# A change to a kernel

A Trainium2 kernel in raw Bass. Each change is traced through the code before it is run; then its result is given, and at the end why.

## The inputs

From the reference program:

~~~python
kernel_name = 'mk_seq_preln_d1_jaxref_r4_84cfb2'
~~~

The reference program's inputs, by name, type and shape:

~~~text
L0_attn_x: float32 [16, 512, 256]
L0_attn_qkv_w: float32 [256, 768]
L0_attn_qkv_b: float32 [768]
L0_attn_proj_w: float32 [256, 256]
L0_attn_proj_b: float32 [256]
L0_attn_norm1_g: float32 [256]
L0_attn_norm1_b: float32 [256]
L0_attn_norm2_g: float32 [256]
L0_attn_norm2_b: float32 [256]
L0_attn_fc1_w: float32 [256, 1024]
L0_attn_fc1_b: float32 [1024]
L0_attn_fc2_w: float32 [1024, 256]
L0_attn_fc2_b: float32 [256]
L0_ffn_alpha: float32 []
L0_ffn_w_gate: float32 [256, 8]
L0_ffn_b_gate: float32 [8]
L0_ffn_W1m: float32 [256, 1024]
L0_ffn_b1m: float32 [1024]
L0_ffn_W2m: float32 [1024, 256]
L0_ffn_b2m: float32 [256]
L0_ffn_W1e: float32 [8, 256, 1024]
L0_ffn_b1e: float32 [8, 1024]
L0_ffn_W2e: float32 [8, 1024, 256]
L0_ffn_b2e: float32 [8, 256]
~~~

## The kernel

This version passes the check below. Parts that the changes do not touch are left out, as marked.

~~~python
from contextlib import ExitStack
import concourse.bass as bass
from concourse import mybir
P = 128
EPS = 1e-5
N_POOL = 25
class Plan:
    def __init__(self):
        self.ops, self.count, self.per, self.stage, self.final = [], {}, {}, None, {}
    def op(self, engine, kind, index, make, waits=(), dma=False, apart=False):
        if kind is not None:
            self.per[kind] = self.per.get(kind, 0) + (16 if dma else 1)
            assert (kind, index) not in self.count, (kind, index)
            self.count[(kind, index)] = self.per[kind]
        self.ops.append((self.stage, engine, kind, make, list(waits), 16 if dma else 1, apart))
    def emit(self, name, engine, sems, row_of, last=False):
        for stage, eng, kind, make, waits, amount, apart in self.ops:
            if eng != name or stage not in row_of:
                continue
            row = row_of[stage]
            least = {}
            for w in waits:
# ... lines 23 to 28 left out
            for k, at in least.items():
                engine.wait_ge(sems[k], row * self.per[k] + at)
            if apart:
                engine.sem_inc(self.idle, 1)
# ... lines 33 to 36 left out
    def __init__(self, runs):
        self.runs = runs
def before(kind, index):
    return ((kind, index), Back(1))
def beside(kind, index):
    return ((kind, index), Back(-1))
def build(nc, x, qkv_w, qkv_b, proj_w, proj_b, g1, b1, g2, b2, fc1_w, fc1_b, fc2_w, fc2_b,
          alpha, w_gate, b_gate, W1m, b1m, W2m, b2m, W1e, b1e, W2e, b2e, out):
    f32, f32r, u32 = mybir.dt.float32, mybir.dt.float32r, mybir.dt.uint32
    ALU, ACT, AX = mybir.AluOpType, mybir.ActivationFunctionType, mybir.AxisListType
    ROWS, T, D = x.shape
    HID = fc1_w.shape[1]
    E = w_gate.shape[1]
    KD, KH, NT = D // P, HID // P, T // P
    HD, RAD = 16, 7
    HS = 4
    QB = P // HS
    NB = T // QB
    KW = 48
    G = 2
    UB = NB // 2
    NP_ = UB // 2
    LEFT = 8
    ZW = LEFT + T + 26
    NCH = 3 * KH
    NX = 2 * KH
    RING = 4
    with ExitStack() as ctx:
        def sb(name, shape, dt=f32):
            return ctx.enter_context(nc.sbuf_tensor(name, shape, dt))
        def pair(name, shape):
            return [sb(f"{name}_hi", shape, f32r), sb(f"{name}_lo", shape, f32r)]
# ... lines 69 to 74 left out
        CW = KD * P + D
# ... lines 76 to 79 left out
        sx = sb("sx", [P, NT, D])
# ... lines 81 to 85 left out
        qm = sb("qm", [P, 2, UB, HS * QB])
        kb = sb("kb", [P, 2, UB, G * KW])
        vb = sb("vb", [P, NB // 2, KD * G, P])
        pr = sb("pr", [P, 2, 2, G, 4, 64])
# ... lines 90 to 93 left out
        hf = sb("hf", [P, 3, T])
        hr = pair("hr", [P, 2, T])
        ident = sb("ident", [P, P])
        band = sb("band", [P, KW])
        hmask = sb("hmask", [P, HS])
        gmask = sb("gmask", [P, G])
        one = sb("one", [1, 1])
        nil = sb("nil", [1, 1])
        ones = one[:, :].to_broadcast([1, P])
        keep = sb("keep", [P, 3])
        bv = sb("bv", [P, D])
        bproj = sb("bproj", [P, D])
        bfc2 = sb("bfc2", [P, D])
        b2all = sb("b2all", [E + 1, D])
        NSM = E * KH + 2 * KH + 2 * KD + 4 * KD
        small = pT[0:NSM, 0, 0, :]
        smallT = sb("smallT", [P, NSM])
        wg = sb("wg", [P, KD, E])
        bg = sb("bg", [1, E])
# ... lines 113 to 124 left out
        al = sb("al", [1, 2])
        NR = 3 * E + 3
        rrow = sb("rrow", [1, NR])
# ... lines 128 to 131 left out
        psB = ctx.enter_context(nc.psum_tensor("psB", [P, 4, 512], f32))
        psA = ctx.enter_context(nc.psum_tensor("psA", [P, 4, 512], f32))
        oE, oM = 0, E * KH
        oF = oM + KH
        oQK = oF + KH
# ... lines 137 to 139 left out
        op = p.op
        def three(eng, dst, a, b, start, stop):
            for n, (u, v) in enumerate(((0, 0), (0, 1), (1, 0))):
                last = eng.matmul(dst, a[u], b[v], start=start and n == 0, stop=stop and n == 2)
            return last
        freed = {b: None for b in range(4)}
        def use(bank, readers):
            freed[bank] = readers
        def bankwait(bank):
            return [(("bank", bank), Back(1))] if freed[bank] is None else list(freed[bank])
        def ffn_weights(n):
            s, e, m = n % RING, n // KH, n % KH
            def load1(sp, row, s=s, e=e, m=m):
                ex = regs[e]
                return sp.dma_start(raw[:, s, 0:KD * P].rearrange("p (k n) -> p k n", k=KD),
                                    W1e[bass.ds(ex, 1), :, m * P:(m + 1) * P].rearrange("a (k p) n -> p (a k) n", p=P))
            def load2(sp, row, s=s, e=e, m=m):
                ex = regs[e]
                return sp.dma_start(raw[:, s, KD * P:], W2e[bass.ds(ex, 1), m * P:(m + 1) * P, :].rearrange("a p n -> p (a n)"))
            free = [("w_hi", n - RING), ("w_lo", n - RING)] if n >= RING else [before("w_hi", NX - RING + n), before("w_lo", NX - RING + n)]
            op("sp", f"raw{s}", (n, 0), load1, free, dma=True)
            op("sp", f"raw{s}", (n, 1), load2, dma=True)
        def ffn_split(n):
            s = n % RING
            free = ("down", KH + n - RING) if n >= RING else before("down", NCH - RING + n)
            op("pool", "w_hi", n, lambda g, r, s=s: g.tensor_scalar(wx[0][:, s, :], raw[:, s, :], 1.0, 0.0, ALU.mult, ALU.add),
               [(f"raw{s}", (n, 1)), free], apart=True)
            op("pool", "w_lo", n, lambda g, r, s=s: g.tensor_tensor(wx[1][:, s, :], raw[:, s, :], wx[0][:, s, :].bitcast(f32), ALU.subtract),
               [("w_hi", n)])
        def chunk_weights(m):
            if m < KH:
                return ([[w[:, k, m * P:(m + 1) * P] for w in wm1] for k in range(KD)], [w[:, m, :] for w in wm2])
            s = (m - KH) % RING
            return ([[w[:, s, k * P:(k + 1) * P] for w in wx] for k in range(KD)], [w[:, s, KD * P:] for w in wx])
        def h_split(kinds, m, pos, fpos, up_key, src, func, bias, h_free, t_free):
            op("act", kinds[0], m, lambda a, r: a.activation(hf[:, fpos, :], src, func, bias=bias), [up_key] + t_free)
            op("act", kinds[1], m, lambda a, r: a.activation(hr[0][:, pos, :], hf[:, fpos, :], ACT.Copy),
               [(kinds[0], m)] + h_free)
            op("dve", kinds[2], m, lambda v, r: v.tensor_tensor(hr[1][:, pos, :], hf[:, fpos, :], hr[0][:, pos, :].bitcast(f32), ALU.subtract),
               [(kinds[1], m)])
        def ffn_up(m):
            w1, _ = chunk_weights(m)
            waits = [("z3_lo", 1)] if m == 0 else []
            if m >= KH:
                waits += [("w_lo", m - KH)]
            waits += [("gelu", m - 2)] if m >= 2 else [before("gelu", NCH - 2 + m)]
            def mm(pe, r, m=m):
                for k in range(KD):
                    last = three(pe, psB[:, m % 2, :], w1[k], [z[:, k, :] for z in z3], k == 0, k == KD - 1)
                return last
            op("pe", "up", m, mm, waits)
        SPLIT = 20
        TR3 = 32
        order = [("f", m) for m in range(SPLIT)] + [("m", m) for m in range(KH)] + [("f", m) for m in range(SPLIT, NCH)]
        def ring_free(q, depth, ffn_kind, mlp_kind):
            me, m = order[q]
            prev, n = order[q - depth]
            if me == "m":
                return [(mlp_kind, n)] if prev == "m" else [before(ffn_kind, n)]
            own = [(ffn_kind, m - depth)] if m >= depth else []
            if q < depth:
                return [before(ffn_kind, NCH - depth + q)]
            return [beside(mlp_kind, n)] + own if prev == "m" else [(ffn_kind, n)]
        def hidden_free(q):
            return ring_free(q, 2, "down", "mdown"), ring_free(q, 3, "h_lo", "mh_lo")
        def ffn_hidden(m, q):
            if m < KH:
                bias = smallT[:, oM + m:oM + m + 1]
            else:
                bias = b1x[:, (m - KH) // KH, m % KH:m % KH + 1]
            h_free, t_free = hidden_free(q)
            h_split(("gelu", "h_hi", "h_lo"), m, q % 2, q % 3, ("up", m), psB[:, m % 2, :], ACT.Gelu_apprx_tanh, bias,
                    h_free, t_free + ([("b1x", 1)] if m == KH else []))
        def ffn_down(m, q):
# ... lines 214 to 218 left out
            def mm(pe, r, j=j, m=m):
                for i in range(NT):
                    a = [h[:, q % 2, i * P:(i + 1) * P] for h in hr]
                    last = three(pe, psB[:, 2 + i // 2, (i % 2) * D:(i % 2 + 1) * D], a, w2,
                                 j == 0 and i % 2 == 0, j == KH - 1 and i % 2 == 1)
                return last
            op("pe", "down", m, mm, waits)
            if j == KH - 1:
                for h in range(2):
                    waits = [("down", m)] + ([("acc", (f - 1, h))] if f else [("acc0", 0)])
                    c = bc[:, 3 * E + f:3 * E + f + 1]
                    sl = acc[:, 2 * h:2 * h + 2, :].rearrange("p i n -> p (i n)")
                    op("dve", "acc", (f, h), lambda v, r, h=h, c=c, sl=sl: v.scalar_tensor_tensor(
                        sl, psB[:, 2 + h, :], c, sl, ALU.mult, ALU.add), waits)
        regs = {}
        def route_load():
            def load(sp, row):
                for e in range(2):
                    regs[e] = sp.value_load(idx[0:1, e:e + 1], min_val=0, max_val=E - 1)
            op("sp", None, None, lambda sp, row: load(sp, row), [("idx", 0)], apart=True)
        def route_bcast():
            b = 1
            def mm(pe, r):
                pe.matmul(psA[:, b, 0:NR], ones, rrow[:, :], start=True, stop=True)
                return pe.matmul(psA[0:E + 1, b, 256:257], rrow[:, 2 * E:3 * E + 1], one[:, :], start=True, stop=True)
            op("pe", "route1", 0, mm, [("rrow", 6), ("bank", b)])
            op("dve", "cb", 0, lambda v, r: v.tensor_copy(cb[:, :], psA[0:E + 1, b, 256:257]),
               [("route1", 0), before("route2", 0)])
            op("dve", "bc", 0, lambda v, r: v.tensor_copy(bc[:, :], psA[:, b, 0:NR]), [before("acc", (2, 1)), before("b1x", 1)])
        def route_b1():
            for k in range(2):
                op("dve", "b1t", k, lambda v, r, k=k: v.tensor_tensor(
                    b1t[:, :, :], smallT[:, oE:oE + E * KH].rearrange("p (e c) -> p c e", e=E),
                    bc[:, k * E:(k + 1) * E].unsqueeze(1).to_broadcast([P, KH, E]), ALU.mult),
                   [("bc", 0)] + ([("b1x", 0)] if k else []))
                op("dve", "b1x", k, lambda v, r, k=k: v.tensor_reduce(b1x[:, k, :], b1t[:, :, :], AX.X, ALU.add),
                   [("b1t", k), before("gelu", NCH - 1)])
        def route_bias():
            b = 1
            op("pe", "route2", 0, lambda pe, r: pe.matmul(psA[:, b, 0:D], cb[:, :].to_broadcast([E + 1, P]), b2all[:, :], start=True, stop=True),
               [("cb", 0), ("bc", 0)])
            op("dve", "acc0", 0, lambda v, r: v.tensor_tensor(
                acc[:, :, :], sx[:, :, :], psA[:, b, 0:D].unsqueeze(1).to_broadcast([P, NT, D]), ALU.add),
               [("route2", 0), before("store", 0), ("x2", 1)])
            use(b, [before("acc0", 0)])
        def norm_before(kind, i, n):
            return before(kind, (2, i) if i is not None else 2) if n == 1 else \
                (kind, (1 - n // 2, i) if i is not None else 1 - n // 2)
        def stats(n, src, ready):
            for i in range(NT):
                op("dve", "st", (n, i), lambda v, r, i=i: v.bn_stats(st[:, i, :], src[:, i, :]),
                   (ready[i] if i < len(ready) else []) + [norm_before("mv", i, n)])
            for i in range(NT):
                op("dve", "mv", (n, i), lambda v, r, i=i, n=n: v.bn_aggr(mv[:, n, i, :], st[:, i, :]),
                   [("st", (n, i))] + ([before("rstd", n)] if i == 0 else []), apart=True)
        def power(n, adds, free):
            w = len(adds) * NT
            at = (0, 2 * NT, 3 * NT)[n]
            for j, (a_, b_) in enumerate(adds):
                op("pool", "vare", (n, j), lambda g, r, j=j, a_=a_, b_=b_: g.tensor_scalar(
                    ve[:, j * NT:(j + 1) * NT], mv[:, n, :, 1], a_, b_, ALU.mult, ALU.add),
                   [("mv", (n, NT - 1)), norm_before("rstd", None, n)], apart=True)
            op("pool", "rstd", n, lambda g, r: g.tensor_tensor(rs[:, at:at + w], ve[:, 0:w], mhalf[:, 0:w], ALU.pow),
               [("vare", (n, len(adds) - 1))] + free)
            return rs[:, at:at + w]
        def norm1_stats():
            stats(0, xin, [[("xload", 0)]])
        def norm1_power():
            power(0, [(1.0, EPS), (1.0 + EPS, EPS * EPS)], [("y", NT - 1)])
        def norm1_z():
            for i in range(NT):
                op("dve", "z", (0, i), lambda v, r, i=i: v.tensor_scalar(
                    tm[:, i, :], xin[:, i, :], mv[:, 0, i, 0:1], rs[:, NT + i:NT + i + 1], ALU.subtract, ALU.mult),
                   [("rstd", 0), ("tr3", 1)] if i == 0 else [])
        def first_norm1():
            for i in range(NT):
                op("dve", "st0", i, lambda v, r, i=i: v.bn_stats(st[:, i, :], xin[:, i, :]))
                op("dve", "mv0", i, lambda v, r, i=i: v.bn_aggr(mv[:, 0, i, :], st[:, i, :]), [("st0", i)], apart=True)
            for j, (a_, b_) in enumerate(((1.0, EPS), (1.0 + EPS, EPS * EPS))):
                op("pool", "vare0", j, lambda g, r, j=j, a_=a_, b_=b_: g.tensor_scalar(
                    ve[:, j * NT:(j + 1) * NT], mv[:, 0, :, 1], a_, b_, ALU.mult, ALU.add), [("mv0", NT - 1)], apart=True)
            op("pool", "rstd0", 0, lambda g, r: g.tensor_tensor(rs[:, 0:2 * NT], ve[:, :], mhalf[:, :], ALU.pow), [("vare0", 1)])
        def first_norm1_z():
            for i in range(NT):
                op("dve", "z0", i, lambda v, r, i=i: v.tensor_scalar(
                    tm[:, i, :], xin[:, i, :], mv[:, 0, i, 0:1], rs[:, NT + i:NT + i + 1], ALU.subtract, ALU.mult),
                   [("rstd0", 0)] if i == 0 else [])
            op("pe", None, None, lambda pe, r: None, [("z0", NT - 1)])
        def norm1_y():
            for i in range(NT):
                op("dve", "y", i, lambda v, r, i=i: v.tensor_scalar(
                    y[:, i, :], xin[:, i, :], mv[:, 0, i, 0:1], rs[:, i:i + 1], ALU.subtract, ALU.mult),
                   [before("sx", 0), before("rstd", 0)] if i == 0 else [])
            op("pool", "yb", 0, lambda g, r: g.tensor_tensor(
                y[:, :, :], y[:, :, :], bproj[:, :].unsqueeze(1).to_broadcast([P, NT, D]), ALU.add), [("y", NT - 1)])
        def transposes(kind, c, bank, waits):
            def mm(pe, r):
                for i in range(NT):
                    last = pe.transpose(psA[:, bank, i * P:(i + 1) * P], tm[:, i, c * P:(c + 1) * P], ident[:, :])
                return last
            op("pe", kind, c, mm, waits + bankwait(bank))
        def split_T(kind, c, bank, src_key, gain, bias, dst, off, free, banks_reader):
            op("act", kind + "_f", c, lambda a, r: a.activation(zf[c], psA[:, bank, :], ACT.Identity, bias=bias, scale=gain),
               [src_key, banks_reader])
            use(bank, [(kind + "_f", c)])
            op("act", kind + "_hi", c, lambda a, r: a.activation(dst[0][:, c, off:off + T], zf[c], ACT.Copy),
               [(kind + "_f", c)] + free)
            op("dve", kind + "_lo", c, lambda v, r: v.tensor_tensor(
                dst[1][:, c, off:off + T], zf[c], dst[0][:, c, off:off + T].bitcast(f32), ALU.subtract),
               [(kind + "_hi", c)])
        def split_plain(kind, c, bank, src_key, dst, off, free, accum=None):
            op("act", kind + "_hi", c, lambda a, r: a.activation(dst[0][:, c, off:off + T], psA[:, bank, :], ACT.Identity, accum_out=accum)
               if accum is not None else a.activation(dst[0][:, c, off:off + T], psA[:, bank, :], ACT.Identity),
               [src_key] + free)
            op("dve", kind + "_lo", c, lambda v, r: v.tensor_tensor(
                dst[1][:, c, off:off + T], psA[:, bank, :], dst[0][:, c, off:off + T].bitcast(f32), ALU.subtract),
               [(kind + "_hi", c)])
            use(bank, [(kind + "_lo", c)])
        def tr1(c):
            transposes("tr1", c, 2 + c, [before("z", (0, NT - 1))])
            zf_free = before("t2_lo", c)
            split_T("t1", c, 2 + c, ("tr1", c), smallT[:, oG1 + c:oG1 + c + 1], smallT[:, oB1 + c:oB1 + c + 1],
                    zT, LEFT, [before("mup", KH - 1)], zf_free)
        q_bank, k_bank = (3, 3), (0, 3)
        def project_qk(c, which, bank):
            col = which * D + c * P
            def mm(pe, r):
                for k in range(KD):
                    last = three(pe, psA[:, bank, :], [w[:, k, col:col + P] for w in wqkv],
                                 [z[:, k, LEFT:LEFT + T] for z in zT], k == 0, k == KD - 1)
                return last
            op("pe", "qk", (c, which), mm, [("t1_lo", 1)] + bankwait(bank))
        def keys(c):
            project_qk(c, 1, k_bank[c])
# ... lines 353 to 361 left out
                for g in range(G):
                    op("pool", "kb", (u, g), lambda e, r, th=th, g=g, win=win: e.tensor_scalar(
                        kb[:, th, :, g * KW:(g + 1) * KW], win, gmask[:, g:g + 1], None, ALU.mult),
                       [("kT", c), ("score", (u - 2, 1)) if c else before("score", (u + 2, 1))], apart=True)
        def queries(c):
            project_qk(c, 0, q_bank[c])
        def query_blocks(u):
            c, th = divmod(u, 2)
            for s in range(HS):
                op("dve", "qm", (u, s), lambda v, r, s=s: v.tensor_scalar(
                    qm[:, th, :, s * QB:(s + 1) * QB],
                    psA[:, q_bank[c], th * UB * QB:(th + 1) * UB * QB].rearrange("p (b q) -> p b q", q=QB),
                    smallT[:, oQK + c:oQK + c + 1], hmask[:, s:s + 1], ALU.add, ALU.mult),
                   [("qk", (c, 0)), ("score", (u - 2, 1)) if c else before("score", (u + 2, 1))])
            use(q_bank[c], [("qm", (u, HS - 1))])
        def zeros():
            op("pool", "zeros", 0, lambda g, r: g.memset(pr[:, :, :, :, :, :], 0.0))
            op("pool", "zeros", 1, lambda g, r: g.memset(vb[:, :, :, :], 0.0))
            op("dve", None, None, lambda v, r: None, [("zeros", 1)])
        def values(n):
            bank = 2
            def mm(pe, r):
                for j in range(2):
                    base = LEFT - RAD + (4 * n + j) * QB
                    for k in range(KD):
                        last = three(pe, psA[:, bank, j * D:(j + 1) * D], [z[:, k, base:base + P] for z in zT],
                                     [w[:, k, 2 * D:] for w in wqkv], k == 0, k == KD - 1)
                return last
            op("pe", "val", n, mm, [("t1_lo", 1)] + bankwait(bank))
            for j in range(2):
                i = 2 * n + j
                kc = 0 if i == 0 else 2 if i == NB // 2 - 1 else 1
                for s in range(2):
                    rows = slice(64 * s, 64 * s + 64)
                    op("dve", "vb", (i, s), lambda v, r, i=i, j=j, s=s, rows=rows, kc=kc: v.scalar_tensor_tensor(
                        vb[rows, i, :, 64 * s:64 * s + 64], bv[rows, :].rearrange("p (g n) -> p g n", n=64),
                        keep[rows, kc:kc + 1], psA[rows, bank, j * D:(j + 1) * D].rearrange("p (g n) -> p g n", n=64),
                        ALU.mult, ALU.add),
                       [("val", n), before("av", (3, 1))])
            use(bank, [("vb", (2 * n + 1, 1))])
        def place(j):
            return 2 * (j % 2) + j // 2
        def score(u, b0):
            th = u % 2
            for h in range(2):
                bank = b0 + h
                def mm(pe, r, h=h, bank=bank):
                    for j in range(4):
                        b = 4 * h + j
                        dst = psA[:, bank, 0:4 * G * KW].rearrange("p (g b k) -> p g b k", g=G, k=KW)[:, :, place(j), :]
                        last = pe.matmul(dst, qm[:, th, b, :], kb[:, th, b, :].rearrange("p (g k) -> p g k", g=G),
                                         start=True, stop=True)
                    return last
                op("pe", "score", (u, h), mm, [("qm", (u, HS - 1)), ("kb", (u, 1))] + bankwait(bank))
                op("dve", "masked", (u, h), lambda v, r, h=h, bank=bank: v.scalar_tensor_tensor(
                    pr[:, th, h, :, :, 0:KW].rearrange("p g b k -> p (g b) k"),
                    psA[:, bank, 0:4 * G * KW].rearrange("p (n k) -> p n k", k=KW), HD ** -0.5,
                    band[:, :].unsqueeze(1).to_broadcast([P, 4 * G, KW]), ALU.mult, ALU.add),
                   [("score", (u, h)), ("trp", (u - 2, 1)) if u >= 2 else before("trp", (u + 2, 1))])
                use(bank, [("masked", (u, h))])
        def unit_scores(u):
            return pr[:, u % 2, :, :, :, 0:KW].rearrange("p t g b k -> p (t g b) k")
        def shift(u):
            th, s = u % 2, unit_scores(u)
            op("dve", "smax", u, lambda v, r: v.tensor_reduce(smax[:, th, :], s, AX.X, ALU.max), [("masked", (u, 1))])
            op("dve", "shift", u, lambda v, r: v.tensor_tensor(
                s, s, smax[:, th, :].unsqueeze(2).to_broadcast([P, UB * G, KW]), ALU.subtract), [("smax", u)])
        def exp(u):
            s = unit_scores(u)
            op("act", "exp", u, lambda a, r: a.activation(s, s, ACT.Exp), [("shift", u)])
        def sums(u):
            th, s = u % 2, unit_scores(u)
            op("dve", "ssum", u, lambda v, r: v.tensor_reduce(smax[:, th, :], s, AX.X, ALU.add), [("exp", u)])
            op("dve", "rinv", u, lambda v, r: v.reciprocal(
                rinv[:, u, :, :, :].rearrange("p t g b -> p (t g b)"), smax[:, th, :]), [("ssum", u)])
        def probT(u, b0):
            th = u % 2
            for g in range(G):
                bank = b0 + g
                def mm(pe, r, g=g, bank=bank):
                    for j in range(NP_):
                        last = pe.transpose(psA[:, bank, j * P:(j + 1) * P], pr[:, th, j // 2, g, 2 * (j % 2):2 * (j % 2) + 2, :].rearrange("p b k -> p (b k)"), ident[:, :])
                    return last
                op("pe", "trp", (u, g), mm, [("exp", u)] + bankwait(bank))
                op("act", "pT", (u, g), lambda a, r, g=g, bank=bank: a.activation(
                    pT[:, g, :, :].rearrange("p j q -> p (j q)"), psA[:, bank, :], ACT.Copy),
                   [("trp", (u, g)), ("av", (u - 1, g)) if u else before("av", (3, g))])
                use(bank, [("pT", (u, g))])
        def attend(u, b0):
            c, th = divmod(u, 2)
            for g in range(G):
                bank = b0 + g
                def mm(pe, r, g=g, bank=bank):
                    for j in range(NP_):
                        last = pe.matmul(psA[:, bank, j * P:(j + 1) * P], pT[:, g, j, :],
                                         vb[:, th * NP_ + j, c * G + g, :], start=True, stop=True)
                    return last
                op("pe", "av", (u, g), mm, [("pT", (u, g)), ("vb", (th * NP_ + NP_ - 1, 1))] + bankwait(bank))
            for h in range(HS):
                for b in range(P // QB):
# ... lines 462 to 472 left out
        def attT(c, bank):
            transposes("trA", c, bank, [("att", (3, HS - 1, P // QB - 1))])
            split_plain("tA", c, bank, ("trA", c), zT, LEFT, [("val", NB // 4 - 1), ("qk", (1, 0))])
        def project(b0):
            for h in range(2):
                bank = b0 + h
                def mm(pe, r, h=h, bank=bank):
                    for j in range(2):
                        i = 2 * h + j
                        for k in range(KD):
                            last = three(pe, psA[:, bank, j * D:(j + 1) * D],
                                         [z[:, k, LEFT + i * P:LEFT + (i + 1) * P] for z in zT],
                                         [w[:, k, :] for w in wproj], k == 0, k == KD - 1)
                    return last
                op("pe", "proj", h, mm, [("tA_lo", 1)] + bankwait(bank))
                sl = y[:, 2 * h:2 * h + 2, :].rearrange("p i n -> p (i n)")
                op("dve", "x1", h, lambda v, r, bank=bank, sl=sl: v.tensor_tensor(sl, sl, psA[:, bank, :], ALU.add),
                   [("proj", h), ("yb", 0)])
                use(bank, [("x1", h)])
        def norm2_stats():
            stats(1, y, [[("x1", 0)], [], [("x1", 1)], []])
            power(1, [(1.0, EPS)], [before("z", (1, NT - 1))])
        def shortcut():
            op("pool", "sx", 0, lambda g, r: g.tensor_tensor(sx[:, :, :], xin[:, :, :], y[:, :, :], ALU.add),
               [("x1", 1), before("acc0", 0)])
            op("pool", "sxb", 0, lambda g, r: g.tensor_tensor(
                sx[:, :, :], sx[:, :, :], bfc2[:, :].unsqueeze(1).to_broadcast([P, NT, D]), ALU.add), [("sx", 0)])
        def norm2_apply():
            for i in range(NT):
                op("dve", "z", (1, i), lambda v, r, i=i: v.tensor_scalar(
                    tm[:, i, :], y[:, i, :], mv[:, 1, i, 0:1], rs[:, 2 * NT + i:2 * NT + i + 1], ALU.subtract, ALU.mult),
                   [("rstd", 1), ("trA", 1)] if i == 0 else [])
        def tr2(c, bank):
            transposes("tr2", c, bank, [("z", (1, NT - 1))])
            split_T("t2", c, bank, ("tr2", c), smallT[:, oG2 + c:oG2 + c + 1], smallT[:, oB2 + c:oB2 + c + 1],
                    zT, LEFT, [("proj", 1)], ("t1_lo", c))
        def mlp_up(m):
            def mm(pe, r):
                for k in range(KD):
                    last = three(pe, psA[:, m % 2, :], [w[:, k, m * P:(m + 1) * P] for w in wf1],
                                 [z[:, k, LEFT:LEFT + T] for z in zT], k == 0, k == KD - 1)
                return last
            op("pe", "mup", m, mm, [("t2_lo", 1)] + bankwait(m % 2))
            use(m % 2, [("mgelu", m)])
        def mlp_hidden(m, q):
            h_free, t_free = hidden_free(q)
            h_split(("mgelu", "mh_hi", "mh_lo"), m, q % 2, q % 3, ("mup", m), psA[:, m % 2, :], ACT.Gelu,
                    smallT[:, oF + m:oF + m + 1], h_free, t_free)
        def mlp_down(m, q):
            def mm(pe, r):
                for i in range(NT):
                    a = [h[:, q % 2, i * P:(i + 1) * P] for h in hr]
                    last = three(pe, psA[:, 2 + i // 2, (i % 2) * D:(i % 2 + 1) * D], a, [w[:, m, :] for w in wf2],
                                 m == 0 and i % 2 == 0, m == KH - 1 and i % 2 == 1)
                return last
            op("pe", "mdown", m, mm, [("mh_lo", m)] + (bankwait(2) + bankwait(3) if m == 0 else []))
            if m == KH - 1:
                for h in range(2):
# ... lines 531 to 534 left out
        def xload():
            op("sp", "xload", 0, lambda sp, r: sp.dma_start(
                xin[:, :, :], x[bass.ds((r + 1) % ROWS, 1), :, :].rearrange("a (i p) n -> p (a i) n", p=P)),
               [("sx", 0), ("y", NT - 1)], dma=True)
        def norm3_stats():
            stats(2, sx, [[("x2", 0)], [], [("x2", 1)], []])
            power(2, [(1.0, EPS)], [before("z", (2, NT - 1))])
        def norm3_apply():
            for i in range(NT):
                op("dve", "z", (2, i), lambda v, r, i=i: v.tensor_scalar(
                    tm[:, i, :], sx[:, i, :], mv[:, 2, i, 0:1], rs[:, 3 * NT + i:3 * NT + i + 1], ALU.subtract, ALU.mult),
                   [("rstd", 2), ("tr2", 1)] if i == 0 else [])
        def tr3(c, bank):
            transposes("tr3", c, bank, [("z", (2, NT - 1))])
            split_plain("z3", c, bank, ("tr3", c), z3, 0, [before("up", NCH - 1), before("router", 0)], msum[:, c:c + 1])
        def router(bank):
            def mm(pe, r):
                for k in range(KD):
                    last = pe.matmul(psA[0:1, bank, 0:E], msum[:, k:k + 1], wg[:, k, :], start=k == 0, stop=k == KD - 1)
                return last
            op("pe", "router", 0, mm, [("z3_hi", 1)] + bankwait(bank))
            use(bank, [("lg", 0)])
            op("dve", "lg", 0, lambda v, r: v.scalar_tensor_tensor(
                lg[:, :], psA[0:1, bank, 0:E], 1.0 / T, bg[:, :], ALU.mult, ALU.add), [("router", 0)])
            op("dve", "m8", 0, lambda v, r: v.max(m8[:, :], lg[:, :]), [("lg", 0)], apart=True)
            op("dve", "idx", 0, lambda v, r: v.max_index(idx[:, :], m8[:, :], lg[:, :]), [("m8", 0), before(f"raw{RING - 1}", (NX - 1, 1))], apart=True)
        def route_row():
            op("dve", "tw", 0, lambda v, r: v.tensor_tensor(tw[:, 0:1], m8[:, 0:1], m8[:, 1:2], ALU.subtract), [("m8", 0)])
            op("act", "tanh", 0, lambda a, r: a.activation(tw[:, 1:2], tw[:, 0:1], ACT.Tanh, scale=0.5), [("tw", 0)])
# ... lines 564 to 584 left out
        pieces.append((proj_w.rearrange("(k p) n -> p k n", p=P), [w[:, :, :] for w in wproj], KD))
        def first_layer(w, dst):
            v = w.rearrange("(k p) n -> p k n", p=P)
            for k in range(KD):
                for h in range(HID // CW):
                    c = slice(h * CW, (h + 1) * CW)
                    pieces.append((v[:, k, c], [d[:, k, c] for d in dst], None))
        def second_layer(w, dst):
            v = w.rearrange("(m p) n -> p m n", p=P)
            n = CW // D
            for m in range(0, KH, n):
                pieces.append((v[:, m:m + n, :], [d[:, m:m + n, :] for d in dst], n))
# ... lines 597 to 600 left out
        def raw_piece(n):
            _, dst, inner = pieces[n]
            width = 1
            for d in dst[0].shape[1:]:
                width *= d
            v = raw[:, n % RING, 0:width]
            return v.rearrange("p (k n) -> p k n", k=inner) if inner else v
        start_steps = []
        FIRST = 2 * KD
        def zero_pads():
            zeros()
        start_steps.append(zero_pads)
        def split_of(n):
            return ("p_lo" if n < FIRST else "g_lo", n)
        def weights(a, b):
            def f():
                for n in range(a, b):
                    s = n % RING
                    _, dst, _ = pieces[n]
                    op("sp", f"praw{s}", n, lambda sp, r, n=n: sp.dma_start(raw_piece(n), pieces[n][0]),
                       [split_of(n - RING)] if n >= RING else [], dma=True)
                    if n < FIRST:
                        op("act", "p_hi", n, lambda a, r, n=n, dst=dst: a.activation(dst[0], raw_piece(n), ACT.Copy), [(f"praw{s}", n)])
                        op("dve", "p_lo", n, lambda v, r, n=n, dst=dst: v.tensor_tensor(
                            dst[1], raw_piece(n), dst[0].bitcast(f32), ALU.subtract), [("p_hi", n)])
                    else:
                        op("pool", "g_hi", n, lambda g, r, n=n, dst=dst: g.tensor_scalar(
                            dst[0], raw_piece(n), 1.0, 0.0, ALU.mult, ALU.add), [(f"praw{s}", n)], apart=True)
                        op("pool", "g_lo", n, lambda g, r, n=n, dst=dst: g.tensor_tensor(
                            dst[1], raw_piece(n), dst[0].bitcast(f32), ALU.subtract), [("g_hi", n)])
            start_steps.append(f)
            return f
        def ready(n):
            def f():
                op("pe", None, None, lambda pe, r: None, [split_of(n - 1)])
            start_steps.append(f)
            return f
        def table(n, func):
            return lambda: op("act", "table", n, lambda a, r: a.activation(nil[:, :], one[:, :], func),
                              [("table", n - 1) if n else before("table", 2)])
        def both(f, *args):
            return lambda: [f(*a) for a in args]
        GELU_TANH = ACT.Gelu_apprx_tanh
        steps = {
            -1: [table(0, GELU_TANH), route_load],
            0: [both(tr1, (0,), (1,))],
            1: [route_row, ready(4)],
            2: [both(keys, (0,)), both(queries, (0,)), route_bcast, both(query_blocks, (0,)), weights(4, 7)],
            3: [route_bias, both(query_blocks, (1,)), zero_pads, both(values, (0,))],
            4: [both(score, (0, 0)), both(shift, (0,)), both(values, (1,)), norm1_y],
            5: [both(keys, (1,)), both(score, (1, 0)), both(shift, (1,)), weights(7, 13)],
            6: [both(exp, (0,), (1,)), both(queries, (1,)), both(query_blocks, (2,)), both(sums, (0,)), route_b1],
            7: [both(probT, (0, 0)), both(values, (2,)), both(sums, (1,))],
            8: [both(query_blocks, (3,)), both(score, (2, 0))],
            9: [both(shift, (2,)), both(attend, (0, 2)), both(probT, (1, 0))],
# ... lines 656 to 674 left out
        def run_steps(s):
            for f in steps.get(s, ()):
                p.stage = "route" if f in route_steps else "start" if f in start_steps else "attn"
                f()
        p.stage = "first"
        first_norm1()
        weights(0, FIRST)()
        p.stage = "second"
        first_norm1_z()
        run_steps(-1)
        loads = 0
        for q in range(len(order) + 2):
            if q < len(order):
                kind, m = order[q]
                if kind == "f":
                    p.stage = "ffn"
# ... lines 691 to 713 left out
        p.stage = "ffn"
        op("sp", "store", 0, lambda sp, r: sp.dma_start(
            out[bass.ds(r, 1), :, :].rearrange("a (i p) n -> p (a i) n", p=P), acc[:, :, :]), [("acc", (2, 1))], dma=True)
        p.final = freed
        sems = {k: ctx.enter_context(nc.semaphore(f"s_{k}")) for k in p.per}
        start = {k: ctx.enter_context(nc.semaphore(f"c_{k}")) for k in
                 ("x", "small", "rows", "pool", "dve", "smallT", "smallP")}
        p.idle = ctx.enter_context(nc.semaphore("c_idle"))
        def prime(engine, name):
            for k in p.per:
                if any(o[1] == name and o[2] == k for o in p.ops):
                    engine.sem_inc(sems[k], p.per[k])
        def runs(engine, name):
            p.emit(name, engine, sems, {"start": 0, "attn": 0})
            with engine.Fori(0, ROWS - 1) as i:
                p.emit(name, engine, sems, {"route": i, "ffn": i, "attn": i + 1})
            p.emit(name, engine, sems, {"route": ROWS - 1, "ffn": ROWS - 1}, last=True)
        def first(engine, name, stage="first"):
            p.emit(name, engine, sems, {stage: 0})
        block = ctx.enter_context(nc.Block())
        @block.sync
        def _(sp):
            prime(sp, "sp")
            sp.dma_start(xin[:, :, :], x[0, :, :].rearrange("(i p) n -> p i n", p=P)).then_inc(start["x"], 16)
            first(sp, "sp")
            rows = [(b1e.rearrange("e (c p) -> (e c) p", p=P), oE, E * KH), (b1m.rearrange("(c p) -> c p", p=P), oM, KH),
                    (fc1_b.rearrange("(c p) -> c p", p=P), oF, KH), (qkv_b.rearrange("(c p) -> c p", p=P)[0:2 * KD, :], oQK, 2 * KD),
                    (g1.rearrange("(c p) -> c p", p=P), oG1, KD), (b1.rearrange("(c p) -> c p", p=P), oB1, KD),
                    (g2.rearrange("(c p) -> c p", p=P), oG2, KD), (b2.rearrange("(c p) -> c p", p=P), oB2, KD)]
            for src, at, n in rows:
                sp.dma_start(small[at:at + n, :], src).then_inc(start["small"], 16)
            row = lambda a: a.rearrange("(o n) -> o n", o=1)
            for src, dst in ((qkv_b[2 * D:3 * D], bv), (proj_b, bproj), (fc2_b, bfc2)):
                sp.dma_start(dst[:, :], row(src).to_broadcast([P, D])).then_inc(start["rows"], 16)
            sp.dma_start(b2all[0:E, :], b2e).then_inc(start["rows"], 16)
            sp.dma_start(b2all[E:E + 1, :], row(b2m)).then_inc(start["rows"], 16)
            sp.dma_start(wg[:, :, :], w_gate.rearrange("(k p) e -> p k e", p=P)).then_inc(start["rows"], 16)
            sp.dma_start(bg[:, :], row(b_gate)).then_inc(start["rows"], 16)
            sp.dma_start(al[:, 0:1], row(alpha)).then_inc(start["rows"], 16)
            sp.wait_ge(start["smallT"], 1)
            runs(sp, "sp")
            sp.wait_ge(sems["store"], (ROWS + 1) * p.per["store"])
        @block.gpsimd
        def _(g):
            prime(g, "pool")
            n = 0
            def link(ins):
                nonlocal n
                n += 1
                ins.then_inc(start["pool"], 1)
                g.wait_ge(start["pool"], n)
            link(g.memset(mhalf[:, :], -0.5))
            link(g.memset(one[:, :], 1.0))
# ... lines 767 to 781 left out
            link(g.affine_select(out=gmask[:, 0:1], in_=gmask[:, 0:1], compare_op=ALU.is_ge, fill=0.0, base=63, pattern=[[0, 1]], channel_multiplier=-1))
            link(g.affine_select(out=gmask[:, 1:2], in_=gmask[:, 1:2], compare_op=ALU.is_ge, fill=0.0, base=-64, pattern=[[0, 1]], channel_multiplier=1))
            link(g.memset(keep[:, :], 1.0))
            link(g.affine_select(out=keep[:, 0:1], in_=keep[:, 0:1], compare_op=ALU.is_ge, fill=0.0, base=-RAD, pattern=[[0, 1]], channel_multiplier=1))
            link(g.affine_select(out=keep[:, 2:3], in_=keep[:, 2:3], compare_op=ALU.is_ge, fill=0.0, base=64 + QB + RAD - 1, pattern=[[0, 1]], channel_multiplier=-1))
            link(g.iota(iota[:, :], pattern=[[1, E]], base=0, channel_multiplier=0, allow_small_or_imprecise_dtypes=True))
            g.wait_ge(start["rows"], 16 * 8)
            g.wait_ge(start["dve"], len(zT) * 2 + 2)
            runs(g, "pool")
            assert n == N_POOL, n
        @block.vector
        def _(v):
            prime(v, "dve")
            zeros = [kT[:, 0:LEFT], kT[:, LEFT + T:ZW]]
            for z in zT:
                zeros += [z[:, :, 0:LEFT].bitcast(f32), z[:, :, LEFT + T:ZW].bitcast(f32)]
            for z in zeros:
                v.memset(z, 0.0).then_inc(start["dve"], 1)
            v.wait_ge(start["x"], 16)
            first(v, "dve")
            v.wait_ge(start["rows"], 16 * 8)
            v.tensor_scalar(rrow[:, 3 * E:3 * E + 1], al[:, 0:1], 0.1, 1.0, ALU.max, ALU.min).then_inc(start["dve"], 1)
            v.wait_ge(start["dve"], len(zeros) + 1)
            v.tensor_scalar(al[:, 1:2], rrow[:, 3 * E:3 * E + 1], -1.0, 1.0, ALU.mult, ALU.add).then_inc(start["dve"], 1)
            v.wait_ge(start["dve"], len(zeros) + 2)
            v.wait_ge(start["smallP"], 1)
            v.tensor_copy(smallT[:, :], psA[:, 0, 0:NSM]).then_inc(start["smallT"], 1)
            v.wait_ge(start["smallT"], 1)
            first(v, "dve", "second")
            v.wait_ge(start["pool"], N_POOL)
            runs(v, "dve")
        @block.scalar
        def _(a):
            prime(a, "act")
            first(a, "act")
            a.wait_ge(start["smallT"], 1)
            a.wait_ge(start["pool"], 4)
            a.wait_ge(start["dve"], len(zT) * 2 + 2)
            runs(a, "act")
        @block.tensor
        def _(pe):
            prime(pe, "pe")
            pe.wait_ge(start["small"], 16 * 8)
            pe.wait_ge(start["pool"], 4)
            pe.transpose(psA[:, 0, 0:NSM], small[:, :], ident[0:NSM, 0:NSM]).then_inc(start["smallP"], 1)
            pe.wait_ge(start["smallT"], 1)
            pe.wait_ge(start["rows"], 16 * 8)
            first(pe, "pe", "second")
            runs(pe, "pe")
_INS = ['L0_attn_x', 'L0_attn_qkv_w', 'L0_attn_qkv_b', 'L0_attn_proj_w', 'L0_attn_proj_b', 'L0_attn_norm1_g',
        'L0_attn_norm1_b', 'L0_attn_norm2_g', 'L0_attn_norm2_b', 'L0_attn_fc1_w', 'L0_attn_fc1_b', 'L0_attn_fc2_w',
        'L0_attn_fc2_b', 'L0_ffn_alpha', 'L0_ffn_w_gate', 'L0_ffn_b_gate', 'L0_ffn_W1m', 'L0_ffn_b1m', 'L0_ffn_W2m',
        'L0_ffn_b2m', 'L0_ffn_W1e', 'L0_ffn_b1e', 'L0_ffn_W2e', 'L0_ffn_b2e']
def kernel(**inputs):
# ... lines 836 to 840 left out
    for name in _INS:
# ... lines 842 to 845 left out
        args.append(nc.dram_tensor("in_" + name, a.shape, mybir.dt.from_np(a.dtype), kind="ExternalInput").ap())
    shape = arrays["in_L0_attn_x"].shape
    args.append(nc.dram_tensor("out_x", shape, mybir.dt.float32, kind="ExternalOutput").ap())
# ... lines 849 to 852 left out
~~~

## The check

Each version is built for the chip and then run in the instruction-level simulator with its race detector on. The run must end, and the outputs must be finite and agree with the reference within bounds. A version can fail by a data race, a semaphore race, a deadlock, NaN or inf, wrong values, a read of memory that it has not written, or a refusal by the build. The simulator fills memory that was never written with NaN and refuses most reads of bytes that still belong to an earlier tile.

## Change 1, to the kernel above

~~~diff
--- before.py
+++ after.py
@@ -97,6 +97,7 @@
         band = sb("band", [P, KW])
         hmask = sb("hmask", [P, HS])
         gmask = sb("gmask", [P, G])
+        hbias = sb("hbias", [P, KD, HS])
         one = sb("one", [1, 1])
         nil = sb("nil", [1, 1])
         ones = one[:, :].to_broadcast([1, P])
@@ -306,9 +307,9 @@
             op("pe", None, None, lambda pe, r: None, [("z0", NT - 1)])
         def norm1_y():
             for i in range(NT):
-                op("dve", "y", i, lambda v, r, i=i: v.tensor_scalar(
+                op("pool", "y", i, lambda g, r, i=i: g.tensor_scalar(
                     y[:, i, :], xin[:, i, :], mv[:, 0, i, 0:1], rs[:, i:i + 1], ALU.subtract, ALU.mult),
-                   [before("sx", 0), before("rstd", 0)] if i == 0 else [])
+                   [before("sx", 0), before("rstd", 0)] if i == 0 else [], apart=True)
             op("pool", "yb", 0, lambda g, r: g.tensor_tensor(
                 y[:, :, :], y[:, :, :], bproj[:, :].unsqueeze(1).to_broadcast([P, NT, D]), ALU.add), [("y", NT - 1)])
         def transposes(kind, c, bank, waits):
@@ -368,16 +369,17 @@
         def query_blocks(u):
             c, th = divmod(u, 2)
             for s in range(HS):
-                op("dve", "qm", (u, s), lambda v, r, s=s: v.tensor_scalar(
-                    qm[:, th, :, s * QB:(s + 1) * QB],
-                    psA[:, q_bank[c], th * UB * QB:(th + 1) * UB * QB].rearrange("p (b q) -> p b q", q=QB),
-                    smallT[:, oQK + c:oQK + c + 1], hmask[:, s:s + 1], ALU.add, ALU.mult),
-                   [("qk", (c, 0)), ("score", (u - 2, 1)) if c else before("score", (u + 2, 1))])
-            use(q_bank[c], [("qm", (u, HS - 1))])
-        def zeros():
-            op("pool", "zeros", 0, lambda g, r: g.memset(pr[:, :, :, :, :, :], 0.0))
-            op("pool", "zeros", 1, lambda g, r: g.memset(vb[:, :, :, :], 0.0))
-            op("dve", None, None, lambda v, r: None, [("zeros", 1)])
+                waits = [("qk", (c, 0)), ("score", (u - 2, 1)) if c else before("score", (u + 2, 1))]
+                dst = qm[:, th, :, s * QB:(s + 1) * QB]
+                src = psA[:, q_bank[c], th * UB * QB:(th + 1) * UB * QB].rearrange("p (b q) -> p b q", q=QB)
+                if s % 2:
+                    op("act", "qm_a", (u, s), lambda a, r, s=s, src=src, dst=dst: a.activation(
+                        dst, src, ACT.Identity, bias=hbias[:, c, s:s + 1], scale=hmask[:, s:s + 1]),
+                       waits)
+                else:
+                    op("dve", "qm_d", (u, s), lambda v, r, s=s, src=src, dst=dst: v.tensor_scalar(
+                        dst, src, smallT[:, oQK + c:oQK + c + 1], hmask[:, s:s + 1], ALU.add, ALU.mult), waits)
+            use(q_bank[c], [("qm_a", (u, HS - 1)), ("qm_d", (u, HS - 2))])
         def values(n):
             bank = 2
             def mm(pe, r):
@@ -412,7 +414,7 @@
                         last = pe.matmul(dst, qm[:, th, b, :], kb[:, th, b, :].rearrange("p (g k) -> p g k", g=G),
                                          start=True, stop=True)
                     return last
-                op("pe", "score", (u, h), mm, [("qm", (u, HS - 1)), ("kb", (u, 1))] + bankwait(bank))
+                op("pe", "score", (u, h), mm, [("qm_a", (u, HS - 1)), ("qm_d", (u, HS - 2)), ("kb", (u, 1))] + bankwait(bank))
                 op("dve", "masked", (u, h), lambda v, r, h=h, bank=bank: v.scalar_tensor_tensor(
                     pr[:, th, h, :, :, 0:KW].rearrange("p g b k -> p (g b) k"),
                     psA[:, bank, 0:4 * G * KW].rearrange("p (n k) -> p n k", k=KW), HD ** -0.5,
@@ -607,9 +609,30 @@
             return v.rearrange("p (k n) -> p k n", k=inner) if inner else v
         start_steps = []
         FIRST = 2 * KD
-        def zero_pads():
-            zeros()
-        start_steps.append(zero_pads)
+        def row_loads():
+            def row(a):
+                return a.rearrange("(o n) -> o n", o=1)
+            loads = [(dst[:, :], row(src).to_broadcast([P, D])) for src, dst in ((qkv_b[2 * D:3 * D], bv), (proj_b, bproj), (fc2_b, bfc2))]
+            loads += [(b2all[0:E, :], b2e), (b2all[E:E + 1, :], row(b2m)), (wg[:, :, :], w_gate.rearrange("(k p) e -> p k e", p=P)),
+                      (bg[:, :], row(b_gate)), (al[:, 0:1], row(alpha))]
+            for n, (dst, src) in enumerate(loads):
+                op("sp", "rows", n, lambda sp, r, dst=dst, src=src: sp.dma_start(dst, src), dma=True)
+        def rows_there():
+            for e in ("pe", "dve", "pool"):
+                op(e, None, None, lambda eng, r: None, [("rows", 7)])
+            for c in range(KD):
+                op("dve", "hbias", c, lambda v, r, c=c: v.tensor_scalar(
+                    hbias[:, c, :], hmask[:, :], smallT[:, oQK + c:oQK + c + 1], None, ALU.mult))
+            op("act", None, None, lambda a, r: None, [("hbias", KD - 1)])
+            op("dve", "alpha", 0, lambda v, r: v.tensor_scalar(rrow[:, 3 * E:3 * E + 1], al[:, 0:1], 0.1, 1.0, ALU.max, ALU.min))
+            op("dve", "alpha", 1, lambda v, r: v.tensor_scalar(al[:, 1:2], rrow[:, 3 * E:3 * E + 1], -1.0, 1.0, ALU.mult, ALU.add), [("alpha", 0)])
+            op("dve", None, None, lambda v, r: None, [("alpha", 1)])
+        def zeros():
+            op("pool", "zeros", 0, lambda g, r: g.memset(pr[:, :, :, :, :, :], 0.0))
+            op("pool", "zeros", 1, lambda g, r: g.memset(vb[:, :, :, :], 0.0))
+        def zeros_there():
+            op("dve", None, None, lambda v, r: None, [("zeros", 1)])
+        start_steps += [rows_there, zeros, zeros_there]
         def split_of(n):
             return ("p_lo" if n < FIRST else "g_lo", n)
         def weights(a, b):
@@ -642,11 +665,11 @@
             return lambda: [f(*a) for a in args]
         GELU_TANH = ACT.Gelu_apprx_tanh
         steps = {
-            -1: [table(0, GELU_TANH), route_load],
+            -1: [table(0, GELU_TANH), route_load, zeros],
             0: [both(tr1, (0,), (1,))],
-            1: [route_row, ready(4)],
+            1: [rows_there, route_row, ready(4)],
             2: [both(keys, (0,)), both(queries, (0,)), route_bcast, both(query_blocks, (0,)), weights(4, 7)],
-            3: [route_bias, both(query_blocks, (1,)), zero_pads, both(values, (0,))],
+            3: [route_bias, both(query_blocks, (1,)), zeros_there, both(values, (0,))],
             4: [both(score, (0, 0)), both(shift, (0,)), both(values, (1,)), norm1_y],
             5: [both(keys, (1,)), both(score, (1, 0)), both(shift, (1,)), weights(7, 13)],
             6: [both(exp, (0,), (1,)), both(queries, (1,)), both(query_blocks, (2,)), both(sums, (0,)), route_b1],
@@ -681,6 +704,7 @@
         weights(0, FIRST)()
         p.stage = "second"
         first_norm1_z()
+        row_loads()
         run_steps(-1)
         loads = 0
         for q in range(len(order) + 2):
@@ -717,7 +741,7 @@
         p.final = freed
         sems = {k: ctx.enter_context(nc.semaphore(f"s_{k}")) for k in p.per}
         start = {k: ctx.enter_context(nc.semaphore(f"c_{k}")) for k in
-                 ("x", "small", "rows", "pool", "dve", "smallT", "smallP")}
+                 ("x", "small", "pool", "dve", "smallT", "smallP")}
         p.idle = ctx.enter_context(nc.semaphore("c_idle"))
         def prime(engine, name):
             for k in p.per:
@@ -742,14 +766,7 @@
                     (g2.rearrange("(c p) -> c p", p=P), oG2, KD), (b2.rearrange("(c p) -> c p", p=P), oB2, KD)]
             for src, at, n in rows:
                 sp.dma_start(small[at:at + n, :], src).then_inc(start["small"], 16)
-            row = lambda a: a.rearrange("(o n) -> o n", o=1)
-            for src, dst in ((qkv_b[2 * D:3 * D], bv), (proj_b, bproj), (fc2_b, bfc2)):
-                sp.dma_start(dst[:, :], row(src).to_broadcast([P, D])).then_inc(start["rows"], 16)
-            sp.dma_start(b2all[0:E, :], b2e).then_inc(start["rows"], 16)
-            sp.dma_start(b2all[E:E + 1, :], row(b2m)).then_inc(start["rows"], 16)
-            sp.dma_start(wg[:, :, :], w_gate.rearrange("(k p) e -> p k e", p=P)).then_inc(start["rows"], 16)
-            sp.dma_start(bg[:, :], row(b_gate)).then_inc(start["rows"], 16)
-            sp.dma_start(al[:, 0:1], row(alpha)).then_inc(start["rows"], 16)
+            first(sp, "sp", "second")
             sp.wait_ge(start["smallT"], 1)
             runs(sp, "sp")
             sp.wait_ge(sems["store"], (ROWS + 1) * p.per["store"])
@@ -785,7 +802,6 @@
             link(g.affine_select(out=keep[:, 0:1], in_=keep[:, 0:1], compare_op=ALU.is_ge, fill=0.0, base=-RAD, pattern=[[0, 1]], channel_multiplier=1))
             link(g.affine_select(out=keep[:, 2:3], in_=keep[:, 2:3], compare_op=ALU.is_ge, fill=0.0, base=64 + QB + RAD - 1, pattern=[[0, 1]], channel_multiplier=-1))
             link(g.iota(iota[:, :], pattern=[[1, E]], base=0, channel_multiplier=0, allow_small_or_imprecise_dtypes=True))
-            g.wait_ge(start["rows"], 16 * 8)
             g.wait_ge(start["dve"], len(zT) * 2 + 2)
             runs(g, "pool")
             assert n == N_POOL, n
@@ -799,15 +815,10 @@
                 v.memset(z, 0.0).then_inc(start["dve"], 1)
             v.wait_ge(start["x"], 16)
             first(v, "dve")
-            v.wait_ge(start["rows"], 16 * 8)
-            v.tensor_scalar(rrow[:, 3 * E:3 * E + 1], al[:, 0:1], 0.1, 1.0, ALU.max, ALU.min).then_inc(start["dve"], 1)
-            v.wait_ge(start["dve"], len(zeros) + 1)
-            v.tensor_scalar(al[:, 1:2], rrow[:, 3 * E:3 * E + 1], -1.0, 1.0, ALU.mult, ALU.add).then_inc(start["dve"], 1)
-            v.wait_ge(start["dve"], len(zeros) + 2)
             v.wait_ge(start["smallP"], 1)
             v.tensor_copy(smallT[:, :], psA[:, 0, 0:NSM]).then_inc(start["smallT"], 1)
+            first(v, "dve", "second")
             v.wait_ge(start["smallT"], 1)
-            first(v, "dve", "second")
             v.wait_ge(start["pool"], N_POOL)
             runs(v, "dve")
         @block.scalar
@@ -825,7 +836,6 @@
             pe.wait_ge(start["pool"], 4)
             pe.transpose(psA[:, 0, 0:NSM], small[:, :], ident[0:NSM, 0:NSM]).then_inc(start["smallP"], 1)
             pe.wait_ge(start["smallT"], 1)
-            pe.wait_ge(start["rows"], 16 * 8)
             first(pe, "pe", "second")
             runs(pe, "pe")
 _INS = ['L0_attn_x', 'L0_attn_qkv_w', 'L0_attn_qkv_b', 'L0_attn_proj_w', 'L0_attn_proj_b', 'L0_attn_norm1_g',
~~~

### Trace

1. Hunks in order.
 - New SBUF buffer `hbias` [P, KD, HS].
 - `norm1_y`: op `y` moves from dve to pool, with `apart=True`; touches `y`, `xin`, `mv`, `rs`.
 - `query_blocks`: kind `qm` becomes `qm_a` (act, s odd) and `qm_d` (dve, s even); touches `qm` and the PSUM bank `q_bank[c]`; `zeros` is moved.
 - `score` waits on both new kinds.
 - `row_loads`, `rows_there`, `zeros`, `zeros_there` are added; kinds `rows`, `hbias`, `alpha`.
 - `steps` -1, 1 and 3 are altered; `row_loads()` is traced in stage "second".
 - `start["rows"]` is removed with its DMAs and its waits on pool, dve and pe; sp emits "second".
 - On dve, the alpha arithmetic leaves the preamble and `first(v, "dve", "second")` goes before the `smallT` wait.

2. `hbias` is 2·4·4 = 32 bytes per partition, if D = 2P as the two-entry `q_bank` suggests. The growth is small. Its writer is `op("dve", "hbias", c, ...)`, which reads `hmask` and `smallT`. That op has stage "start", so it lies in `runs`, after `v.wait_ge(start["pool"], N_POOL)` and `v.wait_ge(start["smallT"], 1)`. `hmask` is built by pool inside the 25 links, and their number is unchanged. Act waits `[("hbias", KD - 1)]` in step 1, ahead of `qm_a` in step 2. Act itself waits for only 4 pool links; does it read `hmask` too early as `scale`? The hbias wait carries dve's wait for all 25, so the mask is covered.

3. Pool `y`, inputs. It reads `mv[:, 0, i, 0:1]` and `rs[:, i:i+1]` as two fp32 pointer scalars in SBUF; the form suits the engine and no PSUM is touched. The skill page on GPSIMD warns that consecutive Pool instructions are not a barrier between cores, and pool's own `rs` needs a real ordering too. In rows after the first, `before("rstd", 0)` gives it, and that rstd followed `("mv", (0, NT-1))`. In row 0 that wait is met by priming. Is `rstd0` then finished? PE waits `("z0", NT - 1)`, and `z0` waits `("rstd0", 0)`. PE then does tr1 and, after its wait for `t1_lo`, qk; pool's `kb` waits `("kT", c)` in step 2, before `y` in step 4. The printed part orders it through that chain, with the `kT` producer in the left-out part of `keys`. Since `vare0` waited `mv0`, row 0's statistics and `xin` are there as well.

4. Pool `y`, overwrites. Who still reads buffer `y` of the previous row? The readers are `yb`, `x1`, `st (1,i)`, `sx` and `z (1,i)`. `before("sx", 0)` covers `sx`, and `x1` because sx waits `("x1", 1)`. For `z (1,i)` dve's `y` had `before("rstd", 0)`, and that rstd followed `("mv", (0, NT-1))`, which dve issues after `z (1,i)`. Pool has also passed `vare (2,·)`, which waits `("mv", (2, NT-1))`; those statistics read `sx` after `x2`. `x2` comes from mdown, mup, t2_lo, tr2 and finally `("z", (1, NT-1))`. So pool has passed all reads by then. The `x2` lines are left out, but `norm3_stats` names `("x2", 0)` as their product.

5. What leaned on `y` being on dve? `xload` waits `("sx", 0), ("y", NT - 1)`. `z (0,i)` also reads `xin`. Since `sx` waits `x1`, which follows the projection and hence tr1, z (0) is finished before the reload. The next row's `mv (0,i)` write follows a statistic that waits `xload`, so it follows `y`. `rstd 0` has `[("y", NT - 1)]` before rewriting `rs`. `yb` waits all four `y`, and `x1` waits `yb`. Each direction has its wait.

6. Split of `query_blocks`, arithmetic. Before: (q + b)·h. Act gives h·q + h·b with `bias=hbias[:, c, s:s+1]`. The two agree up to rounding, and exactly 0 where h is 0. For u = 0 act does s = 1, 3 and dve s = 0, 2, into disjoint column ranges of `qm`. `src` and `dst` are bound as defaults, and `c` belongs to the call. The PE waits `("qm_a", (u, 3))` and `("qm_d", (u, 2))`, the last of each queue; counts on one in-order engine include the earlier ones. Each op has the wait on `score (u-2,1)` or `before("score", (u+2,1))` ahead of overwriting.

7. Bank 3. `use(q_bank[c], ...)` now lists both readers. u = 0 reads columns 0..255 and u = 1 columns 256..511. The `use` of u = 1 replaces that of u = 0, and each queue finishes u = 0 first. `keys(1)` in step 5 takes bank 3 through `bankwait(3)`. `queries(1)` writes it next, u = 2 and 3 read it, and `attend(0, 2)` in step 9 waits for u = 3's pair. The PE never writes under a reader.

8. Do act and dve read bank 3 together? Both wait only `("qk", (c, 0))` and a score, so yes, on all 128 partitions. The skill page on PSUM reports that ScalarE-read with VectorE-read on one bank × quadrant raises `PSUM_COLLISION` on silicon. In the printed passing code `split_plain` has both engines read one bank, but in sequence, `_lo` after `_hi`, so it gives no precedent. As memory accesses, two reads carry no write and cannot change a value in program semantics. Whether the simulator's detector counts read against read is not shown by any printed line. This remains open as a hardware hazard and as the chief risk.

9. `rows`: eight DMAs of 16 give per = 128. sp primes 128, the loads bring it to 256, and `("rows", 7)` is the full count, so no partial DMA count can satisfy it. Stage "second" is emitted by `first(sp, "sp", "second")` before sp's `smallT` wait. Consumers: `bv` in `values` (step 3), `bproj` in `yb` (step 4), `b2all`, `wg`, `bg` and `bfc2` later. All follow step 1, where pe, dve and pool each wait. Act reads none of them in printed code. `al` and `rrow[3E]` are written by `alpha` in "start", ahead of the loop's "route" stage; alpha 1 waits alpha 0, and a closing no-op waits alpha 1.

10. Leftover counts on `start["dve"]`. Pool and act wait `len(zT) * 2 + 2` = 6. The list has 2 `kT` pads plus 4 `zT` pads = 6 memsets, so the two removed alpha increments are not needed. Nothing else printed waits for 8.

11. dve "second" before the `smallT` wait: `z0` reads `xin`, `mv`, `rs` and writes `tm`, none from `smallT`. Its wait `rstd0` comes from pool, whose printed waits ask only for the pads and `mv0`. The `smallT` copy was issued earlier, so PE and sp are not held, and no cycle arises. tr1 on act reads `smallT` after `a.wait_ge(start["smallT"], 1)`.

12. `zeros` in step -1: pool clears `pr` and `vb` earlier, in stage "start", once. The first writers are `vb` (step 3) and `masked` (step 4) on dve, after `zeros_there`. `small` aliases `pT`, not these. The function objects in `start_steps` are those in `steps`, so the stage resolves. The local `zeros` list in the vector block shadows nothing used there.

13. Weighing. Moved reads and removed waits all have replacements, and no deadlock or unwritten read was found. The riskiest new access for ordering is pool's write of `y`, closed by `before("sx", 0)` and the `mv (2,·)` wait. The residual risk is the unordered act and dve read of bank 3, a conflict if the detector models bank collisions between readers. The forecast is a pass, with B as the alternative.

Verdict before the run: it passes the check (chance of passing: 66 in 100).

### Result

The version failed with a data race.

~~~text
PsumBankConflict: PSUM bank conflict (core 0): DVE READ(psA) and the earlier Activation READ(psA) both use PSUM bank 7, partitions 0-31, and nothing orders them: the earlier instruction is Activation instruction #11 and engine DVE is only synchronized with Activation instructions through #9.
Prior Instruction I-2490 : ACT Activation wait:S[s_score]>=6 out=[dt.float32@qm_set+32:[[2048, 128], [128, 8], [1, 32]]] in=[dt.float32@psA_set+1536:[[2048, 128], [1, 256]], dt.float32@hbias_set+1:[[8, 128], [1, 1]], dt.float32@hmask_set+1:[[4, 128], [1, 1]], 0] func=ActivationFunctionType.Identity  update:S[s_qm_a]++1
Current Instruction I-1354 : DVE TensorScalarPtr wait:S[s_score]>=6 out=[dt.float32@qm_set:[[2048, 128], [128, 8], [1, 32]]] in=[dt.float32@psA_set+1536:[[2048, 128], [1, 256]], dt.float32@smallT_set+80:[[92, 128], [1, 1]], dt.float32@hmask_set:[[4, 128], [1, 1]]] op0=AluOpType.add reverse0=False op1=AluOpType.mult reverse1=False apply_transpose=False is_tensor_scalar_addr=False is_scalar_tensor_tensor=False is_tensor_tensor_scan=False negate_second_output=False  update:S[s_qm_d]++1
~~~

## Trying a fix

Step 8 found this: in bank 7 (`psA` bank 3), Activation's `qm_a` (0, 1) and DVE's `qm_d` (0, 0) both wait only `s_score` >= 6 and `qk`. Each pair needs an order, and so does u = 1 or 3 against its predecessor.

~~~diff
--- before.py
+++ after.py
@@ -376,8 +376,9 @@
                     op("act", "qm_a", (u, s), lambda a, r, s=s, src=src, dst=dst: a.activation(
                         dst, src, ACT.Identity, bias=hbias[:, c, s:s + 1], scale=hmask[:, s:s + 1]),
-                       waits)
+                       waits + [("qm_d", (u, HS - 2))])
                 else:
                     op("dve", "qm_d", (u, s), lambda v, r, s=s, src=src, dst=dst: v.tensor_scalar(
-                        dst, src, smallT[:, oQK + c:oQK + c + 1], hmask[:, s:s + 1], ALU.add, ALU.mult), waits)
+                        dst, src, smallT[:, oQK + c:oQK + c + 1], hmask[:, s:s + 1], ALU.add, ALU.mult),
+                       waits + ([("qm_a", (u - 1, HS - 1))] if th else []))
             use(q_bank[c], [("qm_a", (u, HS - 1)), ("qm_d", (u, HS - 2))])
         def values(n):
~~~

Within a unit both ScalarE reads follow the last VectorE read; an odd unit's VectorE reads follow the previous unit's last ScalarE read. Between the two pairs the PE's waits for bank 3 give the order. The forward wait on `qm_d` cannot close a cycle, because VectorE waits only for the previous unit's `qm_a`. No count changes. What remains is a fault that the first hid, perhaps around pool's `y` or the moved loads. Chance of passing: 80 in 100.

The patched version passed the check.

The run confirms that the message is gone and the outputs pass; the patched version was not run on a chip. The patch cures the fault, since any two of these reads on different engines now have an order. It keeps the split but gives up the overlap of ScalarE and VectorE on bank 3. In the forecast, "VectorE waits only for the previous unit's `qm_a`" is false: `waits` also holds `qk` and a score.

## Why change 1 failed

The rule is that of the Trainium skill's PSUM page: two engines must not be in one bank × quadrant at once, reads against reads included. That page measured that colliding readers mostly get wrong data, so on a chip this pair could give wrong values when the reads overlap; no run of this kernel on a chip is shown. Before the change all four slices of every unit were in VectorE's one queue.

The trace in hindsight. Step 8 found the exact pair and cited the PSUM page. It then argued that "two reads carry no write and cannot change a value in program semantics" and left the matter open. That is false for this memory: the cited page says that colliding reads return wrong data, and tells authors to guard by bank × quadrant.

The step also said that no printed line shows whether the detector counts readers. The check fails a version for a data race, and the page's rule counts reads against reads as a collision; an unordered pair on one bank and quadrant was therefore strong ground to forecast a failure.

Step 8 itself observed that `split_plain` orders its two readers, `_lo` after `_hi`, which should have raised the suspicion further. Step 13 then ranked an established unordered pair as "residual risk" and forecast a pass. Step 7 is right about PE writes against readers, but it did not test reader against reader, either within a unit or between one unit and the next on the same bank.

To carry over. When work on one PSUM bank and quadrant is split between ScalarE and VectorE, check that a wait, or a chain of waits, orders the two engines' accesses even if both only read and their outputs are disjoint. An unordered pair of accesses from different engines to the same bank and quadrant is a fault in itself.
